# A change to a kernel

A Trainium2 kernel in raw Bass for eight cores. Each change is traced through the code before it is run; then its result is given, and at the end why.

## The inputs

From the reference program:

~~~python
kernel_name = 'mk_macaron_d1_jaxref_r2_fcdcc5'
_drawn_inputs = setup_inputs
def setup_inputs(seed: int=0):
    np.random.seed(seed)
    _w = jnp.asarray
    def _L0_attn_setup():
        import jax, jax.numpy as jnp
        import numpy as np
        import math
        B, T, D, H = (2, 1024, 512, 16)
        DH = D // H
        def _rope_tensor(t, dh):
            pos = jnp.arange(t, dtype=jnp.float32)
            angles = pos[:, None] / 10000.0 ** (jnp.arange(0, dh, 2, dtype=jnp.float32) / dh)
            rope = jnp.stack([jnp.cos(angles), jnp.sin(angles)], axis=-1).reshape(t, dh)
            return rope
        def _rotate(x):
            return jnp.stack([-x[..., 1::2], x[..., 0::2]], axis=-1).reshape(x.shape)
        key = jax.random.key(seed)
        k1, k2, k3 = jax.random.split(key, 3)
        x = jax.random.normal(k1, (B, T, D), dtype=jnp.float32)
        Wqkv = jax.random.normal(k2, (3 * D, D), dtype=jnp.float32) * 0.02
        bqkv = jnp.zeros((3 * D,), dtype=jnp.float32)
        Wproj = jax.random.normal(k3, (D, D), dtype=jnp.float32) * 0.02
        bproj = jnp.zeros((D,), dtype=jnp.float32)
        return {'x': x, 'Wqkv': Wqkv, 'bqkv': bqkv, 'Wproj': Wproj, 'bproj': bproj}
    _L0_attn_in = _L0_attn_setup()
    def _L0_ffn_setup():
        import jax, jax.numpy as jnp
        import numpy as np
        D_MODEL = 512
        M = 64
        INNER = 16
        key = jax.random.key(seed)
        ks = jax.random.split(key, 9)
        def init(k, shape, fan_in):
            bound = 1.0 / np.sqrt(fan_in)
            return jax.random.uniform(k, shape, jnp.float32, -bound, bound)
        x = jax.random.normal(ks[0], (16, 2048, D_MODEL), dtype=jnp.float32)
        Win = init(ks[1], (D_MODEL, M), D_MODEL)
        bin_ = init(ks[2], (M,), D_MODEL)
        W1 = init(ks[3], (M, INNER), 1)
        b1 = init(ks[4], (M, INNER), 1)
        W2 = init(ks[5], (M, INNER), INNER)
        b2 = init(ks[6], (M,), INNER)
        Wout = init(ks[7], (M, D_MODEL), M)
        bout = init(ks[8], (D_MODEL,), M)
        return {'x': x, 'Win': Win, 'bin_': bin_, 'W1': W1, 'b1': b1, 'W2': W2, 'b2': b2, 'Wout': Wout, 'bout': bout}
    _L0_ffn_in = _L0_ffn_setup()
    _d = {'L0_attn_x': _L0_attn_in['x'], 'L0_attn_Wqkv': _L0_attn_in['Wqkv'], 'L0_attn_bqkv': _L0_attn_in['bqkv'], 'L0_attn_Wproj': _L0_attn_in['Wproj'], 'L0_attn_bproj': _L0_attn_in['bproj'], 'L0_ffn_Win': _L0_ffn_in['Win'], 'L0_ffn_bin_': _L0_ffn_in['bin_'], 'L0_ffn_W1': _L0_ffn_in['W1'], 'L0_ffn_b1': _L0_ffn_in['b1'], 'L0_ffn_W2': _L0_ffn_in['W2'], 'L0_ffn_b2': _L0_ffn_in['b2'], 'L0_ffn_Wout': _L0_ffn_in['Wout'], 'L0_ffn_bout': _L0_ffn_in['bout']}
    _x0 = _d['L0_attn_x']
    _d['L0_attn_x'] = jax.random.normal(jax.random.fold_in(jax.random.key(seed), 1), (4, 2048, 512), dtype=_x0.dtype)
    del _x0
    return _d
def setup_inputs(seed=0):
    import zlib
    import numpy as np
    out = dict(_drawn_inputs(seed))
    spreads = {'L0_attn_bqkv': (0.0, 0.1), 'L0_attn_bproj': (0.0, 0.1)}
    factors = {'L0_ffn_bin_': 8.0}
    for name, (base, spread) in spreads.items():
        noise = np.random.default_rng([zlib.crc32(name.encode()), seed]).standard_normal(out[name].shape)
        drawn = base * np.exp(spread * noise) if base else spread * noise
        out[name] = jnp.asarray(drawn.astype(out[name].dtype))
    for name, factor in factors.items():
        out[name] = (out[name] * factor).astype(out[name].dtype)
    return out
~~~

## The kernel

This version passes the check below. Parts that the changes do not touch are left out, as marked.

~~~python
from contextlib import ExitStack
import numpy as np
import concourse.bass as bass
from concourse import mybir
F32 = mybir.dt.float32
F32R = mybir.dt.float32r
BF16 = mybir.dt.bfloat16
ALU = mybir.AluOpType
ACT = mybir.ActivationFunctionType
AX_X = mybir.AxisListType.X
P = 128
B, S, D, H = 4, 2048, 512, 16
DH = D // H
CORES = 8
PARTNERS = CORES // B
M, INNER = 64, 16
KC = D // P
GT = 4
GTOK = GT * P
OWN = S // PARTNERS
KG = S // GTOK
QG = OWN // GTOK
HG = 4
NHG = H // HG
NE = M * INNER // P
EPS = 1e-5
MASK = -3.0e38
# ... lines 28 to 31 left out
OWN_TILES = tuple(range(0, GT, PARTNERS))
# ... lines 33 to 35 left out
TURNED_SLOTS, PARTS_SLOTS = 2, 2
# ... lines 37 to 42 left out
class FirstClock:
# ... lines 44 to 50 left out
    def hold(self, engine, ready, time):
        self.now[engine] = max(self.now[engine], ready) + time
        return self.now[engine] + self.HOP
    def bank(self, kind):
# ... lines 55 to 74 left out
    def start(self, g, x):
        if x[0] not in self.TENSOR:
            return self.needs(g, x) if x[0] == "stats" else -1.0 if self.needs(g, x) < 1e8 else 1e9
        b = self.bank(x[0])
        return max(self.needs(g, x), self.banks[b][self.uses[b] % 2])
    def take(self, g, x):
        kind, *n = x
        if kind in self.TENSOR:
            b = self.bank(kind)
            slot = self.uses[b] % 2
            done = self.hold("pe", self.start(g, x), self.TENSOR[kind])
            self.uses[b] += 1
            if kind in ("turn", "s", "turn_qk", "hidden", "inner"):
                done = self.hold("act", done, 0.5)
            if kind not in ("hidden", "inner"):
                done = self.hold("dve", done, 1.2 if kind == "ffn" else 0.6)
            self.banks[b][slot] = done
        elif kind == "stats":
            done = self.hold("dve", self.needs(g, x), 3.6 if n == [0] else 1.6)
        elif kind == "norm":
            done = self.hold("dve", self.hold("act", self.needs(g, x), 0.4), 2.2)
        else:
            own = n[0] in OWN_TILES
            done = self.hold("dve", self.hold("pool", self.needs(g, x), 4.9 if own else 2.5), 1.1 if own else 0.6)
# ... lines 99 to 117 left out
def norms_and_projections(nc, sem, small, ps, w, x_in_all, x_mid, q_t, k_t, v_all):
    steps = first_steps()
    turns = [(g, *x) for g, x in steps if x[0] == "turn"]
    turn_at = {x: n for n, x in enumerate(turns)}
    f_uses, q_uses = F_USES, Q_USES
    f_owner = ["dve" if x[0] in ("s", "ffn") else "act" for x in f_uses]
    ident, sel, win, b_in, w1, b1, w2, b2, w_out, ident_bf, masks_bf = (small[n] for n in (
        "ident", "sel", "win", "b_in", "w1", "b1", "w2", "b2", "w_out", "ident_bf", "masks_bf"))
    stats, mean_var, var_eps, std, rstd = (small[n] for n in ("stats", "mean_var", "var_eps", "std", "rstd"))
    with ExitStack() as ctx:
        def sb(n, shape, dt=F32):
            return ctx.enter_context(nc.sbuf_tensor("f_" + n, shape, dt))
        hid = sb("hid", [P, NE, GTOK])
        inner = sb("inner", [P, GTOK])
        s_parts = sb("s_parts", [P, GTOK], F32R)
        xn = sb("xn", [P, 2, GT, D])
        x_sb = sb("x_sb", [P, 2, GT, D])
        assert HG * (S + OWN) <= (NE + 2) * GTOK + 4 * GT * D
        w_mm = sb("w_mm", [P, 2, KC, 3 * D], F32R)
# ... lines 137 to 143 stand in the diff
        products = sb("products", [P, 2, 2 * D])
        qk_parts = sb("qk_parts", [P, PARTS_SLOTS, 2, GTOK], F32R)
        sel32 = products[:, 0, :].rearrange("p (e q) -> p e q", e=NE)
        win32 = products[:, 1, 0:KC * P].rearrange("p (k m) -> p k m", k=KC)
        ps_t, ps_f, ps_q, ps_r = (ps[:, 2 * n:2 * n + 2, :] for n in range(4))
        weights_in, ident_in, win_in, sel_in = sem("weights_in"), sem("ident_in"), sem("win_in"), sem("sel_in")
        bias_in, masks_in, win_high, win_low = sem("bias_in"), sem("masks_in"), sem("win_high"), sem("win_low")
        sel_set = sem("sel_set")
        w_mm_in = [sem("w_mm_in%d" % kc) for kc in range(KC)]
        w_mm_high, w_mm_low, masks_set = sem("w_mm_high"), sem("w_mm_low"), sem("masks_set")
        first_x_in = [sem("first_x_in%d" % j) for j in range(GT)]
        x_in = [sem("x_in0"), sem("x_in1")]
        x_out = [sem("x_out0"), sem("x_out1")]
        ticks, std_done, xn_done = ([sem(name + str(n)) for n in range(2)] for name in ("ticks", "std_done", "xn_done"))
        t_done, t_first, t_free = sem("t_done"), sem("t_first"), sem("t_free")
        f_done, s_first = sem("f_done"), sem("s_first")
# ... lines 160 to 182 left out
        def sync_part(sp, load_first_operands):
            def tokens(g):
                return bass.ds(g * GTOK, GTOK)
# ... lines 186 to 207 left out
            sp.dma_start(masks32[:, :, :], w["masks"]).then_inc(masks_in, 16)
            load_rope(0, 0)
            load_rope(1, 1)
            def store_qk(g, some):
                for h in some:
                    tile, half = TURNED[h]
                    at_tokens = bass.ds(GTOK * g + P * tile if half else P * (GT * g + tile) // PARTNERS, P)
# ... lines 215 to 235 left out
            def store_x(g):
                _, slot = slot_of(g)
                wait_f_taken(sp, g, ("ffn", GT - 1))
                rows = bass.ds(g * GTOK // PARTNERS, GTOK // PARTNERS)
                sp.dma_start(x_mid[rows, :].rearrange("(j p) d -> p j d", p=P), x_sb[:, slot, ::PARTNERS, :])\
# ... lines 241 to 254 left out
        def gpsimd_part(pool):
            def rotate(g, j):
# ... lines 257 to 262 left out
                for n in range(0 if j in OWN_TILES else 1, 2):
                    src = qkv[:, j, n * D:n * D + D].rearrange("p (h t i) -> p h t i", h=H, t=2)
                    for m in range(2):
                        table = rope[:, slot, j, n, m, :].rearrange("p (t i) -> p t i", t=2).unsqueeze(1)
                        dst = products[:, m, n * D:n * D + D].rearrange("p (h t i) -> p h t i", h=H, t=2)
                        pool.tensor_tensor(dst, src if m == 0 else src[:, :, ::-1, :],
                                           table.broadcast_to([P, H, 2, DH // 2]), ALU.mult).then_inc(rope_mul, 1)
# ... lines 270 to 281 left out
        def tensor_part(pe, beside):
# ... lines 283 to 287 left out
            def turn(g, n, kc):
# ... lines 289 to 292 left out
                for j in range(GT):
                    mm = pe.transpose(ps_t[:, use % 2, P * j:P * j + P], xn[:, n, j, P * kc:P * kc + P], ident[:, :])
                mm.then_inc(t_done, 1)
            def inputs(g):
# ... lines 297 to 300 left out
                for kc in range(KC):
                    for w_part, x_part in SPLITS:
                        mm = pe.matmul(ps_f[:, use % 2, :], win[:, w_part, kc, :], xt[:, 0, x_part, kc, :],
                                       start=kc == 0 and (w_part, x_part) == SPLITS[0],
                                       stop=kc == KC - 1 and (w_part, x_part) == SPLITS[-1])
                mm.then_inc(f_done, 1)
# ... lines 307 to 314 left out
            def inner_out(g):
# ... lines 316 to 319 left out
                for j in range(NE):
                    lane = slice(DH * (j % 4), DH * (j % 4) + DH)
                    mm = pe.matmul(ps_f[lane, use % 2, :], w2[:, j, :], hid[:, j, :], start=j < 4, stop=j >= NE - 4)
                mm.then_inc(f_done, 1)
# ... lines 324 to 330 left out
            def project(g, j, n):
# ... lines 332 to 336 left out
                for kc in range(KC):
                    for x_part, w_part in SPLITS:
                        mm = pe.matmul(ps_q[:, use % 2, :], xt[:, 1, x_part, kc, P * j:P * j + P],
# ... lines 340 to 342 left out
                mm.then_inc(q_done, 1)
            def turn_heads(g, h):
# ... lines 345 to 348 left out
                for hg in range(NHG):
                    mm = pe.transpose(ps_r[:, h % 2, P * hg:P * hg + P],
                                      turned_in[:, tile % TURNED_SLOTS, D * half + P * hg:D * half + P * hg + P],
                                      ident[:, :])
                mm.then_inc(r_done, 1)
# ... lines 354 to 359 left out
        def scalar_part(act, beside):
# ... lines 361 to 368 left out
            def masks():
                act.wait_ge(masks_in, 16)
                act.copy(ident_bf[:, :], ident[:, :]).then_inc(masks_set, 1)
                act.copy(masks_bf[:, :, :], masks32[:, :, :]).then_inc(masks_set, 1)
# ... lines 373 to 407 left out
            for n, (g, (kind, *x)) in enumerate(steps):
# ... lines 409 to 413 left out
                if g == 0 and (kind, *x) == ("norm", 1):
                    masks()
        def vector_part(dve, beside):
# ... lines 417 to 422 left out
            def statistics(g, n):
# ... lines 424 to 438 left out
                dve.tensor_scalar(var_eps[:, n, :], mean_var[:, n, :, 1], EPS, None, ALU.add).then_inc(ticks[n], 1)
            def norm(g, n):
# ... lines 441 to 444 left out
                dve.reciprocal(rstd[:, n, 0, :], std[:, n, :]).then_inc(ticks[n], 1)
                tick(STAT_TICKS + 1)
                dve.tensor_tensor(rstd[:, n, 1, :], rstd[:, n, 0, :], rstd[:, n, 0, :], ALU.mult).then_inc(ticks[n], 1)
                tick(STAT_TICKS + 2)
                dve.tensor_tensor(rstd[:, n, 2, :], rstd[:, n, 1, :], var_eps[:, n, :], ALU.mult).then_inc(ticks[n], 1)
                tick(STAT_TICKS + 3)
                dve.tensor_scalar(rstd[:, n, 1, :], rstd[:, n, 2, :], -0.5, 1.5, ALU.mult, ALU.add).then_inc(ticks[n], 1)
                tick(STAT_TICKS + 4)
                dve.tensor_tensor(rstd[:, n, 3, :], rstd[:, n, 0, :], rstd[:, n, 1, :], ALU.mult).then_inc(ticks[n], 1)
                tick(STAT_TICKS + 5)
                for j in range(GT):
                    dve.tensor_scalar(xn[:, n, j, :], x_sb[:, slot, j, :], mean_var[:, n, j, 0:1], rstd[:, n, 3, j:j + 1],
# ... lines 457 to 462 left out
            def inputs(g):
# ... lines 464 to 466 left out
                dve.scalar_tensor_tensor(out=s_parts[M:P, :], in0=ps_f[M:P, use % 2, :], scalar=b_in[M:P, 0:1],
                                         in1=s_parts[M:P, :].bitcast(F32), op0=ALU.add, op1=ALU.subtract)\
                   .then_inc(f_free["dve"], 1)
            def ffn(g, j):
# ... lines 471 to 473 left out
                dve.scalar_tensor_tensor(out=x_sb[:, slot, j, :], in0=ps_f[:, use % 2, :], scalar=0.5,
                                         in1=x_sb[:, slot, j, :], op0=ALU.mult, op1=ALU.add)\
# ... lines 476 to 479 left out
            def project(g, j, n):
# ... lines 481 to 485 left out
                dve.tensor_tensor(qkv[:, j, D * n:D * n + D], ps_q[:, use % 2, :], bias[:, D * n:D * n + D],
                                  ALU.add).then_inc(q_free, 1)
            def rotate(g, j):
                dve.wait_ge(rope_mul, g * MULS_THROUGH[-1] + MULS_THROUGH[j])
                before = j - TURNED_SLOTS
                dve.wait_ge(r_done, g * HALVES + R_DONE_CREDIT + TURNED_THROUGH[before]
                            - (HALVES if before < 0 else 0))
                some = slice(0 if j in OWN_TILES else D, 2 * D)
                dve.tensor_tensor(turned_in[:, j % TURNED_SLOTS, some], products[:, 0, some], products[:, 1, some],
                                  ALU.add)\
# ... lines 496 to 530 left out
        def masks_ready(eng):
# ... lines 532 to 537 left out
        return {"steps": steps, "sync": sync_part, "gpsimd": gpsimd_part, "tensor": tensor_part, "scalar": scalar_part,
                "vector": vector_part, "projected": projected, "normalised": normalised, "rotated": rotated,
                "values_stored": values_stored, "heads_stored": heads_stored, "masks_ready": masks_ready,
                "banks_free": banks_free, "stored": stored}
M_BANKS, ST_BANKS = (0, 1, 2), (3, 4, 5)
Y_BANK, DEN_BANK = 6, 7
PROB_SLOTS, SUM_SLOTS = 4, 2
# ... lines 545 to 547 left out
ONES_ROWS = 2
Q_ROWS = 3 * DH + ONES_ROWS
KEY_TILES = PARTNERS * GT
UNITS = [(hg, g) for hg in range(NHG) for g in range(QG)]
FT = 2
FTOK = FT * P
FG = OWN // FTOK
PAIRED = (0, P)
def first_query(g, t):
    return P * max(0, t // PARTNERS - GT * g)
def off_diagonal(g, t):
    return t // PARTNERS < GT * g
# ... lines 560 to 565 left out
def sum_groups(g):
    full = [t for t in tiles_of(g) if off_diagonal(g, t)]
    return [full[i:i + QUAD] for i in range(0, len(full), QUAD)] + [
        [t, t + 1] for t in tiles_of(g) if not off_diagonal(g, t) and t % PARTNERS == 0 and first_query(g, t) in PAIRED]
def chunks_of(g, r):
    return (GT * g + r) // PARTNERS + 1
def chunk_width(g, r, c):
    return PARTNERS * P * ((GT * g + r) % PARTNERS + 1) if c == chunks_of(g, r) - 1 else GTOK
def max_steps():
    out, small, due, chunks = [], [], [], 0
    for n, (hg, g) in enumerate(UNITS):
# ... lines 577 to 579 left out
        for h in range(HG):
            for r in range(GT):
                for c in range(chunks_of(g, r)):
# ... lines 583 to 591 left out
def main_steps():
    tiles = [(hg, g, t) for hg, g in UNITS for t in tiles_of(g)]
    out = []
    for n in range(len(tiles) + 1):
        if n < len(tiles):
            hg, g, t = tiles[n]
            out += [("st", hg, g, t, h) for h in range(HG)]
            out += [("add", hg, g, t) for some in sum_groups(g) if t in some[1:]]
# ... lines 600 to 613 left out
def tensor_time(step):
    whole = {"st": 0.22, "pv": 0.92, "den": 0.92, "sum": 0.92}.get(step[0], 0.0)
    return whole * (GTOK - first_query(*step[2:4])) / GTOK if whole else 0.0
def attention(nc, sem, steps, before, consts, ps, w, q_t, k_t, v_all, yt_all, memory):
    count, nth = {}, {}
    for x in steps:
        kind = adder(*x[1:3]) if x[0] == "add" else {"chunk": "top", "rows": "top"}.get(x[0])
# ... lines 621 to 627 left out
    group_of = {(hg, g, t): (hg, g, some[0]) for hg, g in UNITS for some in sum_groups(g) for t in some}
    groups = [(x[1], x[2], x[3]) for x in steps if x[0] == "sum"]
    group_order = sorted(groups, key=lambda x: tile_at[x])
    slot_of_group = {x: n % SUM_SLOTS for n, x in enumerate(group_order)}
    assert groups == group_order
    unit_at = {u: n for n, u in enumerate(UNITS)}
    row_order = [x[1:] for x in steps if x[0] == "negate"]
    row_slot = {x: n % 2 for n, x in enumerate(row_order)}
    den_first, den_last, sums_before = {}, {}, {}
    n_sums = 0
    for x in steps:
        n_sums += x[0] == "sum"
        if x[0] in ("sum", "den"):
            den_first.setdefault((x[1], x[2]), x)
            den_last[x[1], x[2]] = x
        elif x[0] == "take":
            sums_before[x] = n_sums
    q_sb, k_sb, v_sb, probs, sums, y_den = (memory[n] for n in ("q_sb", "k_sb", "v_sb", "probs", "sums", "y_den"))
    ident, ident_bf, masks_bf, ones = (consts[n] for n in ("ident", "ident_bf", "masks_bf", "ones"))
    chunk_max, neg_max, neg_parts = (consts[n] for n in ("chunk_max", "neg_max", "neg_parts"))
    ones_set = sem("ones_set")
    qk_in = [[sem("qk_in%d_%d" % (a, g)) for g in range(QG)] for a in range(2)]
    v_in = [[sem("v_in%d_%d" % (a, g)) for g in range(QG)] for a in range(2)]
    scored, max_free, rows_taken = sem("scored"), sem("max_free"), sem("rows_taken")
    negated, high_done, rows_ready = sem("negated"), sem("high_done"), sem("rows_ready")
    st_done, exp_done, sums_used = sem("st_done"), sem("exp_done"), sem("sums_used")
    adds_done = {engine: sem("adds_done_" + engine) for engine in ("gpsimd", "vector")}
    tile_used = sem("tile_used")
    y_taken, inverted = sem("y_taken"), sem("inverted")
    y_done, last_y_done = sem("y_done"), sem("last_y_done")
    y_out = [sem("y_out0"), sem("y_out1")]
    ROWS_SET = {(0, 0): 2, (0, 1): 3, (1, 0): 4}
    def operand_wait(eng, hg, g):
        eng.wait_ge(qk_in[hg % 2][g], (hg // 2 + 1) * 6 * 16)
    def wait_adds(eng, hg, g, t):
        eng.wait_ge(adds_done[adder(hg, g)], nth[adder(hg, g), hg, g, t])
    def add_through(x):
        some = next(s for s in sum_groups(x[1]) if x[2] in s)
        return x[0], x[1], max(x[2], some[1])
# ... lines 667 to 672 left out
    def max_banks_free(eng):
        eng.wait_ge(max_free, count["chunk"])
# ... lines 675 to 678 left out
    def load_qk(sp, hg, g):
        a = hg % 2
        for tile, source, parts, n_tok in ((k_sb[a], k_t, (0, 1, 0), S // QG), (q_sb[a], q_t, (0, 0, 1), GTOK)):
            for n, part in enumerate(parts):
                src = source[hg, part, :, bass.ds(g * n_tok, n_tok)]
                sp.dma_start(tile[DH * n:DH * n + DH, :, g * n_tok:g * n_tok + n_tok].bitcast(F32),
# ... lines 685 to 690 left out
    def load_first_operands(sp):
        before["normalised"](sp)
        before["heads_stored"](sp, KG // QG)
        load_qk(sp, 0, 0)
    def sync_part(sp, load_last_weights):
        before["projected"](sp)
        before["values_stored"](sp, KG // QG)
        load_v(sp, 0, 0)
        before["stored"](sp)
# ... lines 700 to 709 left out
        for hg, g in UNITS:
# ... lines 711 to 717 left out
    def gpsimd_start(pool):
        pool.memset(ones[:, :], 1.0).then_inc(ones_set, 1)
        before["normalised"](pool)
        for g in range(QG):
            pool.wait_ge(ones_set, 1 + g)
            keys = slice(g * S // QG, (g + 1) * S // QG)
            pool.memset(k_sb[0][3 * DH:Q_ROWS, :, keys].bitcast(F32), 1.0).then_inc(ones_set, 1)
        before["projected"](pool)
        pool.wait_ge(ones_set, 1 + QG)
        pool.memset(k_sb[1][3 * DH:Q_ROWS, :, :].bitcast(F32), 1.0).then_inc(ones_set, 1)
        pool.wait_ge(ones_set, 2 + QG)
        before["stored"](pool)
    def add(eng, hg, g, t):
# ... lines 731 to 733 left out
        c0 = first_query(g, t)
        out = sums[:, slot_of_group[first], :, c0:]
        if t == some[1]:
# ... lines 737 to 739 left out
            source = probs[:, tile_at[hg, g, t - 1] % PROB_SLOTS, :, c0:]
# ... lines 741 to 744 left out
        eng.tensor_tensor(out, source, probs[:, tile_at[x] % PROB_SLOTS, :, c0:], ALU.add)\
           .then_inc(adds_done[adder(hg, g)], 1)
    def divide(eng, hg, g, first):
        n = unit_at[hg, g]
        end = next(e for f, e in pieces_of(hg) if f == first)
        eng.wait_ge(inverted, nth["invert", hg, g, end - 1])
        y = y_den[:, n % 2, 0, P * first:P * end]
        eng.tensor_tensor(y, y, y_den[:, n % 2, 1, P * first:P * end], ALU.mult)\
           .then_inc(last_y_done if hg == NHG - 1 else y_done, 1)
    def wait_max_bank(pe, n):
        if n >= len(M_BANKS):
            user = top_kind[n - len(M_BANKS)]
            pe.wait_ge(max_free if user[0] == "chunk" else rows_taken, nth[user])
    def chunk(pe, hg, g, h, r, c):
        n, a = nth["top", hg, g, h, r, c] - 1, hg % 2
        if h == 0 and r == 0 and c == 0:
            operand_wait(pe, hg, g)
        if n == 0:
# ... lines 763 to 776 stand in the diff
        wait_max_bank(pe, n)
        pe.wait_ge(rows_ready, nth["low", hg, g, h])
        for r in range(GT):
            mm = pe.transpose(ps[0:ONES_ROWS, M_BANKS[n % len(M_BANKS)], P * r:P * r + P],
                              neg_parts[:, row_slot[hg, g, h], r, :], ident[:, :])
        mm.then_inc(scored, 1)
    def scores_t(pe, hg, g, t, h):
        n, a = nth["st", hg, g, t, h] - 1, hg % 2
        if n == 0:
            before["banks_free"](pe)
        if t == 0 and h == 0 and (hg, g) in ROWS_SET:
            pe.wait_ge(ones_set, ROWS_SET[hg, g])
        if t == 0:
            pe.wait_ge(rows_taken, nth["rows", hg, g, h])
        if n >= len(ST_BANKS):
            pe.wait_ge(exp_done, n - len(ST_BANKS) + 1)
        c0, diagonal = first_query(g, t), not off_diagonal(g, t)
        out = ps[:, ST_BANKS[n % len(ST_BANKS)], :]
        mm = pe.matmul(out[:, c0:GTOK], k_sb[a][:, h, P * t:P * t + P], q_sb[a][:, h, GTOK * g + c0:GTOK * g + GTOK],
# ... lines 796 to 802 stand in the diff
        x, a = (hg, g, t), hg % 2
        if t == 0:
            for half in range(g + 1):
                pe.wait_ge(v_in[a][half], (hg // 2 + 1) * 16)
            if unit_at[hg, g] > 0:
                of = UNITS[unit_at[hg, g] - 1]
                pe.wait_ge(y_taken, nth["take", *of])
        pe.wait_ge(exp_done, nth["st", hg, g, t, HG - 1])
        c0 = first_query(g, t)
        for h in range(HG):
            lane = slice(DH * h, DH * h + DH)
            mm = pe.matmul(ps[lane, Y_BANK, c0:GTOK], v_sb[a][:, t, lane], probs[:, tile_at[x] % PROB_SLOTS, h, c0:GTOK],
                           start=t == 0, stop=t == tiles_of(g)[-1])
        if x in group_of:
            mm.then_inc(tile_used, 1)
    def denominators(pe, kind, hg, g, t):
        x = (hg, g, t)
        c0 = first_query(g, t)
# ... lines 821 to 827 left out
        for h in range(HG):
            mm = pe.matmul(ps[DH * h:DH * h + DH, DEN_BANK, c0:GTOK], ones[:, :], source[:, h, c0:GTOK],
                           start=step == den_first[hg, g], stop=step == den_last[hg, g])
        mm.then_inc(sums_used if kind == "sum" else tile_used, 1)
# ... lines 832 to 842 left out
    def scalar_step(act, kind, *x):
        if kind == "rows":
# ... lines 845 to 847 left out
            act.copy(q_sb[hg % 2][3 * DH:Q_ROWS, h, GTOK * g:GTOK * g + GTOK],
                     ps[0:ONES_ROWS, M_BANKS[n % len(M_BANKS)], :]).then_inc(rows_taken, 1)
        elif kind == "st":
# ... lines 851 to 857 left out
            c0 = first_query(g, t)
            if n == 0:
                before["projected"](act)
                before["rotated"](act)
            act.wait_ge(st_done, n + 1)
            act.activation(probs[:, tile % PROB_SLOTS, h, c0:GTOK], ps[:, ST_BANKS[n % len(ST_BANKS)], c0:GTOK], ACT.Exp)\
               .then_inc(exp_done, 1)
        elif kind == "take":
            hg, g = x
            n = unit_at[x]
            act.wait_ge(tile_used, tile_at[hg, g, tiles_of(g)[-1]] + 1)
            act.wait_ge(sums_used, sums_before[kind, *x])
            if n >= 2:
                act.wait_ge(y_out[n % 2], 16 * (n // 2))
            act.copy(y_den[:, n % 2, 0, :], ps[:, Y_BANK, :])
            act.copy(y_den[:, n % 2, 1, :], ps[:, DEN_BANK, :]).then_inc(y_taken, 1)
    def vector_step(dve, kind, *x):
        if kind == "chunk":
# ... lines 876 to 884 stand in the diff
            dve.wait_ge(max_free, nth["chunk", hg, g, h, GT - 1, chunks_of(g, GT - 1) - 1])
            for r in range(0, GT, PARTNERS):
                some = slice(r, r + PARTNERS)
                dve.tensor_reduce(neg_max[:, slot, some], chunk_max[:, slot, some, 0:chunks_of(g, r)], AX_X, ALU.max,
                                  negate=True).then_inc(negated, 1)
        elif kind == "high":
            slot = row_slot[x]
            dve.wait_ge(negated, nth["negate", *x] * (GT // PARTNERS))
            dve.tensor_copy(neg_parts[:, slot, :, 0].bitcast(F32R), neg_max[:, slot, :]).then_inc(high_done, 1)
        elif kind == "low":
            slot = row_slot[x]
            dve.wait_ge(high_done, nth["high", *x])
            dve.tensor_tensor(neg_parts[:, slot, :, 1].bitcast(F32R), neg_max[:, slot, :], neg_parts[:, slot, :, 0],
                              ALU.subtract).then_inc(rows_ready, 1)
        elif kind == "invert":
            hg, g, r = x
# ... lines 901 to 905 left out
    return {"sync": sync_part, "load_first_operands": load_first_operands, "gpsimd_start": gpsimd_start,
            "add": add, "divide": divide, "tensor_step": tensor_step,
# ... lines 908 to 915 left out
ROWS_OF, TURNED_OF = (0, 0, 0, 1), (0, 1, 0, 2)
# ... lines 917 to 932 left out
class Clock:
# ... lines 934 to 936 left out
    def __init__(self):
        self.now = dict.fromkeys(("pe", "act", "dve", "pool"), 0.0)
        self.done = {}
        self.max_banks = [0.0] * len(M_BANKS)
# ... lines 941 to 946 left out
    def hold(self, engine, ready, time):
        start = max(self.now[engine], ready)
        self.now[engine] = start + time
        return start + time + self.HOP
# ... lines 951 to 955 left out
    def ready(self, x):
# ... lines 957 to 959 left out
        if kind == "chunk":
            ready = self.max_banks[self.tops % len(M_BANKS)]
# ... lines 962 to 973 left out
        if kind == "rows":
            return max(self.max_banks[self.tops % len(M_BANKS)], self.at("low", *x[1:]))
# ... lines 976 to 985 left out
        if kind == "sum":
            some = next(s for s in sum_groups(x[2]) if x[3] in s)
            return self.at("add", x[1], x[2], some[-1])
# ... lines 989 to 1003 left out
            elif kind == "inner":
                needs = [("hidden", f, NE - 1)]
            else:
                needs = [("inner", f)]
            n = had_before(ROWS_OF if kind == "hidden" else TURNED_OF, f)
            if n is not None and kind in ("turn", "inputs", "hidden", "inner"):
                needs.append({"turn": ("inputs", n), "inputs": ("hidden", n, NE - 1), "hidden": ("inner", n),
                              "inner": ("out", n, FT - 1)}[kind])
            ready = max([ready] + [self.done.get(y, 1e9) for y in needs])
            return ready
        return None
    def take(self, x):
        kind = x[0]
        done = None
        if kind == "chunk":
# ... lines 1019 to 1026 stand in the diff
        elif kind == "rows":
            n = self.tops % len(M_BANKS)
            ready = self.ready(x)
            self.tops += 1
            pe = self.hold("pe", ready, 0.25)
            done = self.max_banks[n] = self.hold("act", pe, 0.5)
        elif kind == "st":
            hg, g, t, h = x[1:]
            width = GTOK - first_query(g, t)
            n = self.sts % len(ST_BANKS)
            ready = self.ready(x)
            self.sts += 1
            pe = self.hold("pe", ready, width / 2370.0 + (0 if off_diagonal(g, t) else 0.06))
            if h == 0:
                self.slot_of[x[1:4]] = self.tiles % PROB_SLOTS
                self.tiles += 1
            done = self.st_banks[n] = self.hold("act", max(pe, self.slots[self.slot_of[x[1:4]]]), 0.05 + width / 1200.0)
        elif kind == "add":
# ... lines 1045 to 1051 left out
            columns = HG * (GTOK - first_query(g, t))
            if adder(hg, g) == "vector":
                done = self.hold("dve", ready, 0.1 + columns / 960.0)
            else:
                done = self.hold("pool", ready, 0.1 + columns / 456.0)
            for tile in (t, t - 1):
                self.slots[self.slot_of[hg, g, tile]] = max(self.slots[self.slot_of[hg, g, tile]], done)
        elif kind in ("pv", "sum", "den"):
            time = tensor_time(x)
            done = self.hold("pe", self.ready(x), time)
# ... lines 1062 to 1066 left out
        elif kind == "take":
            done = self.hold("act", self.now["pe"], 0.96)
        elif kind == "invert":
            done = self.hold("dve", self.at("take", *x[1:3]), 0.87)
        elif kind == "divide":
            end = next(e for f, e in pieces_of(x[1]) if f == x[3])
            last = x[1] == NHG - 1
            done = self.hold("dve" if last else "pool", self.at("invert", *x[1:3], end - 1), 0.35 if last else 1.25)
        elif kind == "w_proj":
            done = self.hold("pool", self.hold("act", 0.0, 0.48), 1.25)
        elif kind == "split":
            done = self.hold("pool", self.hold("act", 0.0, 0.48), 1.25)
        elif kind == "last_split":
            f = x[1]
            ready = self.at("divide", NHG - 1, f // EARLY_FROM, FT * (f % EARLY_FROM))
            done = self.hold("dve", self.hold("act", ready, 0.27), 0.35)
        elif kind == "bias":
            done = self.hold("pool", 0.0, 2.5)
        elif kind == "stats":
            done = self.hold("dve", self.at("proj", x[1], FT - 1), 1.8)
        elif kind == "norm":
            done = self.hold("dve", self.hold("act", self.at("stats", x[1]), 0.3), 1.9)
        elif kind in FINAL_TENSOR_TIME:
            bank = self.final_bank(x)
# ... lines 1091 to 1093 left out
            pe = self.hold("pe", ready, FINAL_TENSOR_TIME[kind])
            if kind in ("turn", "inputs"):
                done = self.hold("dve", self.hold("act", pe, 0.27), 0.33)
            else:
                done = self.hold("act" if kind in ("hidden", "inner") else "dve", pe, 0.35 if kind == "hidden" else 0.6)
            self.final_banks[bank] = done
        self.done[x] = done
    def ready_for_bank(self, x):
        return self.max_banks[(self.tops - 1) % len(M_BANKS)]
# ... lines 1103 to 1155 left out
def projection_and_last(nc, sem, att, steps, consts, ps, w, x_mid, yt_all, y_den, memory, out):
# ... lines 1157 to 1166 left out
    bank_of, before = {}, {}
    last_in, turn_of = {}, {}
    for x in uses:
# ... lines 1170 to 1172 left out
        before[x] = last_in.get(bank_of[x])
        last_in[bank_of[x]] = x
    behind_main = next(x for x in uses if bank_of[x] > M_BANKS[-1])
    ident, sel, win, b_in, w1, b1, w2, b2, w_out = (consts[n] for n in (
        "ident", "sel", "win", "b_in", "w1", "b1", "w2", "b2", "w_out"))
    stats, mean_var, var_eps, std, rstd = (consts[n] for n in ("stats", "mean_var", "var_eps", "std", "rstd"))
# ... lines 1179 to 1206 left out
    def load_x(sp, n):
        sp.dma_start(x_sb[n][:, :, :], x_mid[bass.ds(n * GTOK, GTOK), :].rearrange("(j p) d -> p j d", p=P))\
# ... lines 1209 to 1223 left out
    def gpsimd_step(pool, kind, *x):
# ... lines 1225 to 1236 left out
        elif kind == "bias":
# ... lines 1238 to 1240 left out
            for j in range(FT):
                n, tile = place(f, j)
                pool.tensor_tensor(x_sb[n][:, tile, :], x_sb[n][:, tile, :], bias[:, :], ALU.add).then_inc(x_biased, 1)
    def tensor_step(pe, kind, *x):
# ... lines 1245 to 1253 left out
        if before[step]:
            taken_from(pe, before[step])
        bank = ps[:, bank_of[step], :]
        if kind in ("early", "proj"):
# ... lines 1258 to 1260 left out
            for hg in some:
# ... lines 1262 to 1265 left out
                for y_part, w_part in SPLITS:
                    mm = pe.matmul(bank[:, :], (y_high, y_low)[y_part][n][:, hg, P * tile:P * tile + P],
                                   w_proj[:, w_part, hg, :], start=hg == some[0] and (y_part, w_part) == SPLITS[0],
                                   stop=hg == some[-1] and (y_part, w_part) == SPLITS[-1])
        elif kind == "turn":
# ... lines 1271 to 1273 left out
            for j in range(FT):
                mm = pe.transpose(bank[:, P * j:P * j + P], xn[ROWS_OF[f]][:, j, P * kc:P * kc + P], ident[:, :])
        elif kind == "inputs":
            taken_from(pe, ("turn", f, KC - 1))
            for kc in range(KC):
                for w_part, x_part in SPLITS:
                    mm = pe.matmul(bank[:, 0:FTOK], win[:, w_part, kc, :], xt[TURNED_OF[f]][:, x_part, kc, :],
                                   start=kc == 0 and (w_part, x_part) == SPLITS[0],
                                   stop=kc == KC - 1 and (w_part, x_part) == SPLITS[-1])
        elif kind == "hidden":
# ... lines 1284 to 1286 left out
            mm = pe.matmul(bank[:, 0:FTOK], sel[:, j, :], s_parts[TURNED_OF[f]][:, :], start=True, stop=True)
        elif kind == "inner":
            taken_from(pe, ("hidden", f, NE - 1))
            for j in range(NE):
                lane = slice(DH * (j % 4), DH * (j % 4) + DH)
                mm = pe.matmul(ps[lane, bank_of[step], 0:FTOK], w2[:, j, :], hid[ROWS_OF[f]][:, j, :], start=j < 4,
                               stop=j >= NE - 4)
        elif kind == "out":
# ... lines 1295 to 1297 left out
            mm = pe.matmul(bank[:, :], inner[TURNED_OF[f]][:, P * j:P * j + P], w_out[:, :], start=True, stop=True)
        mm.then_inc(used, 1)
    def scalar_step(act, kind, *x):
# ... lines 1301 to 1321 left out
        elif kind == "turn":
# ... lines 1323 to 1329 left out
            act.copy(xt[TURNED_OF[f]][:, 0, kc, :], ps[:, bank_of[step], 0:FTOK]).then_inc(turned_high, 1)
        elif kind == "inputs":
# ... lines 1332 to 1334 left out
            act.activation(s_parts[TURNED_OF[f]][:, :], ps[:, bank_of[step], 0:FTOK], ACT.Identity, bias=b_in[:, 0:1])\
               .then_inc(s_high, 1)
        elif kind == "hidden":
# ... lines 1338 to 1343 left out
            act.activation(hid[ROWS_OF[f]][:, j, :], ps[:, bank_of[step], 0:FTOK], ACT.Relu, bias=b1[:, j:j + 1],
                           scale=w1[:, j:j + 1]).then_inc(taken[True], 1)
        elif kind == "inner":
# ... lines 1347 to 1349 left out
            act.activation(inner[TURNED_OF[f]][:, :], ps[:, bank_of[step], 0:FTOK], ACT.Identity, bias=b2[:, 0:1])\
               .then_inc(taken[True], 1)
    def vector_step(dve, kind, *x):
# ... lines 1353 to 1357 left out
        if kind in ("early", "proj"):
# ... lines 1359 to 1365 left out
            dve.tensor_tensor(x_sb[n][:, tile, :], ps[:, bank_of[step], :], x_sb[n][:, tile, :], ALU.add)\
# ... lines 1367 to 1372 left out
        elif kind == "stats":
# ... lines 1374 to 1380 left out
            dve.tensor_scalar(var_eps[:, n, first:first + FT], mean_var[:, n, first:first + FT, 1], EPS, None, ALU.add)\
               .then_inc(ticks[f], 1)
        elif kind == "norm":
            base = FINAL_STAT_TICKS
            r = rstd[:, n, :, first:first + FT]
# ... lines 1386 to 1392 left out
            dve.tensor_scalar(r[:, 1, :], r[:, 2, :], -0.5, 1.5, ALU.mult, ALU.add).then_inc(ticks[f], 1)
# ... lines 1394 to 1400 left out
        elif kind == "turn":
# ... lines 1402 to 1404 left out
            dve.tensor_tensor(turned[:, 1, kc, :], ps[:, bank_of[step], 0:FTOK], turned[:, 0, kc, :].bitcast(F32),
                              ALU.subtract).then_inc(taken[False], 1)
        elif kind == "inputs":
            dve.wait_ge(s_high, nth[step])
            dve.scalar_tensor_tensor(out=s_parts[TURNED_OF[f]][M:P, :], in0=ps[M:P, bank_of[step], 0:FTOK],
                                     scalar=b_in[M:P, 0:1], in1=s_parts[TURNED_OF[f]][M:P, :].bitcast(F32), op0=ALU.add,
                                     op1=ALU.subtract).then_inc(taken[False], 1)
        elif kind == "out":
            j = x[1]
            used_by(dve, step)
            dve.scalar_tensor_tensor(out=x_sb[n][:, first + j, :], in0=ps[:, bank_of[step], :], scalar=0.5,
                                     in1=x_sb[n][:, first + j, :], op0=ALU.mult, op1=ALU.add).then_inc(taken[False], 1)
    return {"load_weights": load_weights, "sync": sync_part, "gpsimd_step": gpsimd_step, "tensor_step": tensor_step,
            "scalar_step": scalar_step, "vector_step": vector_step}
def macaron_block(nc, x, w, out):
    x_mid = nc.dram_tensor("x_mid", (OWN, D), F32).ap()
    q_t = nc.dram_tensor("q_t", (NHG, 2, P, OWN), F32).ap()
    k_t = nc.dram_tensor("k_t", (NHG, 2, P, S), F32).ap()
    v_all = nc.dram_tensor("v_all", (S, D), F32).ap()
    yt_all = nc.dram_tensor("yt_all", (QG, NHG, P, GTOK), F32).ap()
    with ExitStack() as ctx:
        def sem(name):
            return ctx.enter_context(nc.semaphore(name))
        def tensors(stack, **shapes):
            return {n: stack.enter_context(nc.sbuf_tensor("s_" + n, shape, dt)) for n, (shape, dt) in shapes.items()}
        consts = tensors(
# ... lines 1431 to 1437 stand in the diff
        first = norms_and_projections(nc, sem, consts, ps, w, x, x_mid, q_t, k_t, v_all)
        with ExitStack() as part:
            memory = {"q_sb": [], "k_sb": [], "v_sb": []}
            for a in range(2):
                t = tensors(part, **{"k%d" % a: ([Q_ROWS, HG, S], F32R), "q%d" % a: ([Q_ROWS, HG, OWN], F32R),
                                     "v%d" % a: ([P, S // P, P], F32)})
                for n in "kqv":
                    memory[n + "_sb"].append(t[n + "%d" % a])
            memory |= tensors(part, probs=([P, PROB_SLOTS, HG, GTOK], F32), sums=([P, SUM_SLOTS, HG, GTOK], F32),
                              y_den=([P, 2, 2, GTOK], F32))
            late = tensors(part, w_proj=([P, 2, KC, D], F32R), bias=([P, D], F32))
            with ExitStack() as stage:
                late |= tensors(stage, w_stage=([P, KC, D], F32))
            late |= tensors(part, y_low1=([P, NHG, GTOK], F32R))
        with ExitStack() as part:
            late |= tensors(part, y_high0=([P, NHG, GTOK], F32R), y_low0=([P, NHG, GTOK], F32R), x0=([P, GT, D], F32),
                            x1=([P, GT, D], F32), y_high1=([P, NHG, GTOK], F32R), xn0=([P, FT, D], F32),
# ... lines 1455 to 1463 left out
        att = attention(nc, sem, steps, first, consts, ps, w, q_t, k_t, v_all, yt_all, memory)
        last = projection_and_last(nc, sem, att, steps, consts, ps, w, x_mid, yt_all, memory["y_den"], late, out)
        beside, rest = beside_first(first["steps"], steps)
        with nc.Block() as block:
# ... lines 1468 to 1473 left out
            def _(pool):
                first["gpsimd"](pool)
                att["gpsimd_start"](pool)
                for kind, *x in steps:
                    if kind == "add" and adder(*x[:2]) == "gpsimd":
                        att["add"](pool, *x)
# ... lines 1480 to 1493 left out
            def vector_step(dve, kind, *x):
                if kind in ("chunk", "negate", "high", "low", "invert"):
                    att["vector_step"](dve, kind, *x)
                elif kind == "add" and adder(*x[:2]) == "vector":
                    att["add"](dve, *x)
# ... lines 1499 to 1512 left out
            @block.vector
            def _(dve):
                first["vector"](dve, lambda eng, n: [vector_step(eng, *x) for x in beside.get(n, [])])
                for x in rest:
                    vector_step(dve, *x)
def token_order(part):
    tokens = np.arange(S).reshape(S // (PARTNERS * P), P, PARTNERS).swapaxes(1, 2)
    return np.roll(tokens, -part, axis=1).reshape(S)
def constants():
    c = {"ident": np.eye(P, dtype=np.float32)}
    unit = np.arange(NE * P) // INNER
    c["sel"] = (np.arange(P)[:, None] % M == unit[None, :]).astype(np.float32).reshape(P, NE, P)
    return c
def core_constants(part):
    order = token_order(part)
# ... lines 1528 to 1534 stand in the diff
    own = np.concatenate([cos, sin], 1)
    other = np.concatenate([-(1 - cos), 1 - sin], 1)
    both = np.stack([own, other], 1)
    table = np.stack([both * np.float32(DH ** -0.5), both], 1).astype(np.float32)
    c["rope"] = table.reshape(S, 4 * DH)[order]
    return c
def kernel(L0_attn_x, L0_attn_Wqkv, L0_attn_bqkv, L0_attn_Wproj, L0_attn_bproj, L0_ffn_Win, L0_ffn_bin_, L0_ffn_W1,
           L0_ffn_b1, L0_ffn_W2, L0_ffn_b2, L0_ffn_Wout, L0_ffn_bout):
    import concourse.bacc as bacc
    from concourse.bass_utils import run_bass_kernel_spmd
    def heads(a):
        a = np.asarray(a).reshape((H, 3, DH) + np.asarray(a).shape[1:])
        qk = a[:, :2].reshape((H, 2, DH // 2, 2) + a.shape[3:])
        qk = np.moveaxis(qk, 3, 2).reshape((H, 2, DH) + a.shape[3:])
        return np.concatenate([qk, a[:, 2:]], 1).swapaxes(0, 1).reshape((3 * D,) + a.shape[3:])
    place = [DH * (m // 8 % 4) + 8 * (m // 32) + m % 8 for m in range(M)]
    w2 = np.zeros((P, NE, DH), np.float32)
    b2 = np.zeros((P, 1), np.float32)
    w_out = np.zeros((P, D), np.float32)
    for m in range(M):
        row = INNER * (m % 8)
        w2[row:row + INNER, m // 8, place[m] % DH] = np.asarray(L0_ffn_W2)[m]
        b2[place[m], 0] = np.asarray(L0_ffn_b2)[m]
        w_out[place[m]] = np.asarray(L0_ffn_Wout)[m]
    b2[DH // 2, 0] = 1.0
    w_out[DH // 2] = np.asarray(L0_ffn_bout)
    arrays = {
        "w_qkv": heads(L0_attn_Wqkv).T, "b_qkv": heads(L0_attn_bqkv),
        "w_proj": np.asarray(L0_attn_Wproj).T, "b_proj": np.asarray(L0_attn_bproj),
        "w_in": np.asarray(L0_ffn_Win),
        "b_in": np.concatenate([np.asarray(L0_ffn_bin_)] * 2).reshape(P, 1),
        "w1": np.asarray(L0_ffn_W1).reshape(NE, P).T, "b1": np.asarray(L0_ffn_b1).reshape(NE, P).T,
        "w2": w2, "b2": b2, "w_out": w_out, **constants(),
    }
    x = np.asarray(L0_attn_x)
    per_part = [core_constants(part) for part in range(PARTNERS)]
    in_maps = []
    for core in range(CORES):
# ... lines 1573 to 1579 stand in the diff
    result = run_bass_kernel_spmd(nc, in_maps, core_ids=list(range(CORES)))
    parts = np.stack([np.asarray(r["out"]) for r in result.results]).reshape(B, PARTNERS, OWN, D)
    return parts.swapaxes(1, 2).reshape(B, S, D)
~~~

## The check

Each version is built for the chip and then run in the instruction-level simulator with its race detector on. The run must end, and the outputs must be finite and agree with the reference within bounds. A version can fail by a data race, a semaphore race, a deadlock, NaN or inf, wrong values, a read of memory that it has not written, or a refusal by the build. The simulator fills memory that was never written with NaN and refuses most reads of bytes that still belong to an earlier tile. The race detector takes semaphore waits and drains, with what follows from them, as order. Queue order serves between TensorE's matmuls and transposes, except in the row-tile case below; on another engine it does not order a compute instruction's write after an earlier compute instruction's read, whatever the distance. It also counts as data races, when nothing orders them, two engines on one PSUM bank and 32-partition quadrant, reads included; two matmuls from different row tiles of one tiling mode into one bank and quadrant; and two Pool instructions in which different Q7 cores both read or both write the same 16 partitions, the cores being counted from each operand's start partition. A wait on an engine's compute instruction covers its earlier compute instructions. Most reads of SBUF or PSUM bytes last written under another tensor's name are refused, padding included.

## Change 1, to the kernel above

~~~diff
--- before.py
+++ after.py
@@ -137,7 +137,7 @@
         xt = sb("xt", [P, 2, 2, KC, GTOK], F32R)
         bias = sb("bias", [P, 3 * D])
         rope = sb("rope", [P, 2, GT, 2, 2, DH])
-        masks32 = sb("masks32", [P, 2, PARTNERS * P])
+        masks32 = sb("masks32", [P, 3, PARTNERS * P])
         qkv = sb("qkv", [P, GT, 3 * D])
         stage = qkv
         turned_in = sb("turned_in", [P, TURNED_SLOTS, 2 * D])
@@ -763,14 +763,11 @@
             before["normalised"](pe)
             before["masks_ready"](pe)
         wait_max_bank(pe, n)
-        width, diagonal = chunk_width(g, r, c), c == chunks_of(g, r) - 1
+        width = chunk_width(g, r, c)
         bank = ps[:, M_BANKS[n % len(M_BANKS)], :]
         row = GTOK * g + P * r
         mm = pe.matmul(bank[:, 0:width], q_sb[a][0:3 * DH, h, row:row + P],
-                       k_sb[a][0:3 * DH, h, GTOK * c:GTOK * c + width], start=True, stop=not diagonal)
-        if diagonal:
-            mm = pe.matmul(bank[:, width - PARTNERS * P:width], ident_bf[:, :], masks_bf[:, 0, :],
-                           start=False, stop=True)
+                       k_sb[a][0:3 * DH, h, GTOK * c:GTOK * c + width], start=True, stop=True)
         mm.then_inc(scored, 1)
     def rows(pe, hg, g, h):
         n = nth["top", hg, g, h] - 1
@@ -796,7 +793,7 @@
                        start=True, stop=not diagonal)
         if diagonal:
             partner = t % PARTNERS
-            mm = pe.matmul(out[:, c0:c0 + P], ident_bf[:, :], masks_bf[:, 1, P * partner:P * partner + P],
+            mm = pe.matmul(out[:, c0:c0 + P], ident_bf[:, :], masks_bf[:, 2, P * partner:P * partner + P],
                            start=False, stop=True)
         mm.then_inc(st_done, 1)
     def products(pe, hg, g, t):
@@ -876,9 +873,17 @@
             hg, g, h, r, c = x
             n = nth["top", *x] - 1
             dve.wait_ge(scored, n + 1)
-            dve.tensor_reduce(chunk_max[:, row_slot[hg, g, h], r, c:c + 1],
-                              ps[:, M_BANKS[n % len(M_BANKS)], 0:chunk_width(g, r, c)], AX_X, ALU.max)\
-               .then_inc(max_free, 1)
+            width = chunk_width(g, r, c)
+            scores = ps[:, M_BANKS[n % len(M_BANKS)], 0:width]
+            largest = chunk_max[:, row_slot[hg, g, h], r, c:c + 1]
+            if c == chunks_of(g, r) - 1:
+                if n == 0:
+                    before["masks_ready"](dve)
+                mask = masks_bf[:, 0:2, :].rearrange("p a k -> p (a k)")
+                dve.tensor_tensor_reduce(scores, scores, mask[:, GTOK - width:GTOK], 1.0, MASK,
+                                         ALU.add, ALU.max, largest).then_inc(max_free, 1)
+            else:
+                dve.tensor_reduce(largest, scores, AX_X, ALU.max).then_inc(max_free, 1)
         elif kind == "negate":
             hg, g, h = x
             slot = row_slot[x]
@@ -1019,8 +1024,7 @@
             width = chunk_width(*x[2:3], *x[4:6])
             n = self.tops % len(M_BANKS)
             self.tops += 1
-            masked = x[5] == chunks_of(x[2], x[4]) - 1
-            pe = self.hold("pe", self.ready_for_bank(x), width / 2370.0 + (0.11 if masked else 0))
+            pe = self.hold("pe", self.ready_for_bank(x), width / 2370.0)
             done = self.max_banks[n] = self.hold("dve", pe, 0.07 + width / 960.0)
         elif kind in ("negate", "high", "low"):
             done = self.hold("dve", self.now["dve"], 0.2 if kind == "negate" else 0.1)
@@ -1431,7 +1435,7 @@
             ctx, ident=([P, P], F32), sel=([P, NE, P], F32R), win=([P, 2, KC, P], F32R), b_in=([P, 1], F32),
             w1=([P, NE], F32), b1=([P, NE], F32), w2=([P, NE, DH], F32), b2=([P, 1], F32), w_out=([P, D], F32),
             stats=([P, 2, GT, 6], F32), mean_var=([P, 2, GT, 2], F32), var_eps=([P, 2, GT], F32), std=([P, 2, GT], F32),
-            rstd=([P, 2, 4, GT], F32), ident_bf=([P, P], BF16), masks_bf=([P, 2, PARTNERS * P], BF16),
+            rstd=([P, 2, 4, GT], F32), ident_bf=([P, P], BF16), masks_bf=([P, 3, PARTNERS * P], BF16),
             ones=([P, DH], F32), chunk_max=([P, 2, GT, KG], F32),
             neg_max=([P, 2, GT], F32), neg_parts=([P, 2, GT, ONES_ROWS], F32))
         ps = ctx.enter_context(nc.psum_tensor("ps", [P, 8, GTOK], F32))
@@ -1528,7 +1532,7 @@
     block = order[:PARTNERS * P]
     allowed = block[None, :] <= block[:P, None]
     by_key = allowed.reshape(P, PARTNERS, P).transpose(2, 1, 0).reshape(P, PARTNERS * P)
-    c = {"masks": np.where(np.stack([allowed, by_key], 1), 0.0, MASK).astype(np.float32)}
+    c = {"masks": np.where(np.stack([np.ones_like(allowed), allowed, by_key], 1), 0.0, MASK).astype(np.float32)}
     angles = np.arange(S, dtype=np.float32)[:, None] / np.float32(10000.0) ** (
         np.arange(0, DH, 2, dtype=np.float32) / np.float32(DH))
     cos, sin = np.cos(angles), np.sin(angles)
@@ -1573,7 +1577,7 @@
         batch, part = divmod(core, PARTNERS)
         own = {"x": x[batch][token_order(part)], **per_part[part]}
         in_maps.append({"in_" + k: np.ascontiguousarray(v) for k, v in {**arrays, **own}.items()})
-    nc = bacc.Bacc("TRN2", target_bir_lowering=False, num_devices=CORES)
+    nc = bacc.Bacc("TRN2", target_bir_lowering=False, num_devices=CORES, dynamic_dma_scratch_size=4096)
     aps = {k[3:]: nc.dram_tensor(k, v.shape, F32, kind="ExternalInput").ap() for k, v in in_maps[0].items()}
     out = nc.dram_tensor("out", (OWN, D), F32, kind="ExternalOutput").ap()
     macaron_block(nc, aps["x"], aps, out)
~~~

### Trace

1. The hunks in order.
 - `masks32` goes from 2 to 3 planes, [P,3,256] fp32, +1024 B per partition. Everything allocated after it in the first part moves up 1024 B.
 - `chunk` on PE loses the mask matmul and writes banks 0..2 with one matmul, `start=True, stop=True`.
 - `scores_t` takes the key mask from plane 2 instead of 1.
 - `vector_step` "chunk": the last chunk uses `tensor_tensor_reduce` in place on the PSUM bank with planes 0:2 of `masks_bf`. Other chunks keep `tensor_reduce`.
 - The clock drops 0.11 from masked chunks on PE.
 - `masks_bf` goes to 3 planes, +512 B.
 - Host masks become ones, `allowed`, `by_key`.
 - `Bacc` gets `dynamic_dma_scratch_size=4096`.

2. Host data. `allowed` is [128,256] and `by_key` is [128,256]. `np.stack([np.ones_like(allowed), allowed, by_key], 1)` is [128,3,256], and plane 0 is all True, so it holds 0.0. The DRAM tensor takes its shape from the array. `sp.dma_start(masks32[:, :, :], w["masks"])` then matches, and `act.copy(masks_bf[:, :, :], masks32[:, :, :])` writes all three planes. -3e38 is within bf16's range.

3. Do the indices pick the right mask? The flattened planes 0:2 are columns 0..255 zero and 256..511 `allowed`. First chunk g=0, r=0, c=0: `chunks_of` = 1, so it is the last chunk. Width is 256*(0%2+1) = 256, and the slice 256:512 is `allowed`. For r=1: chunks 1, width 512, slice 0:512, zeros then `allowed`. The old matmul added the mask at `width-256:width`, the same columns. For g=1, r=3: 7//2+1 = 4 chunks. c=0..2 are plain and of width 512; c=3 has width 256*(7%2+1) = 512 and is masked in its last 256 columns. These are the same sums as before, now formed in fp32 on DVE.

4. Values. Each row admits its own key, so the maximum comes from a real score. score + -3e38 stays finite, and the seed `MASK` loses to any real score. The op order is ADD then MAX, with scale 1.0. `chunk_max` gets [P,1] in fp32. The Trainium skill does not print the argument order of this builder. The call reads out, two inputs, scale, seed, two ops, accumulator, which agrees in kind with every operand passed.

5. Is the new operand set legal? VectorE may take one tensor input from PSUM, and a PSUM write must be of a 4-byte dtype: `scores` is the only PSUM input, the output is fp32, and the mask is bf16 in SBUF. Both inputs start at partition 0, so there is no quadrant mismatch. Reading and writing the same elements in place at equal index has no partial overlap, and a PSUM operand excludes the two-port modes.

6. Bank ordering. DVE now writes the bank as well as reading it. It does so after `dve.wait_ge(scored, n + 1)`, and the next PE user waits in `wait_max_bank` for `max_free` ≥ nth of the chunk three tops back. That increment sits on the new instruction, so it covers both the read and the write. For top 3, the user is top 0 with nth = 1, and the wait passes only after DVE is done. The "rows" transposes go through the same wait.

7. `chunk_max` readers: `negate` waits `max_free` up to the row's last chunk, and every branch increments `max_free` once. Counts are unchanged. Slot reuse of `chunk_max` two rows later has the same waits as before.

8. `masks_bf` read by DVE: a new reader on a new engine. The only writer is ACT. At n == 0, which is (0,0,0,0,0) if that chunk heads the top order, `before["masks_ready"](dve)` is called inside the masked branch. That chunk is masked by step 3. Independently, PE calls `masks_ready` at n == 0 before its matmul, and `scored` carries that order on. The body of `masks_ready` is left out, but it takes an engine and PE relies on it for the same bytes.

9. `scores_t` plane 2 at `P*partner` is `by_key`, previously plane 1. PE removed code: no wait went with the mask matmul. `diagonal` is no longer used in `chunk`. A start/stop group of one matmul is complete.

10. Space, first part, in bytes: hid 16384, inner 2048, s_parts 2048, xn 16384, x_sb 16384, w_mm 49152, xt 32768, bias 6144, rope 4096, masks32 3072, qkv 24576, turned_in 8192, products 8192, qk_parts 8192: 197632. Constants with 32-byte padding were 13984 and are now 14496. The sum is 212128.

11. Space, attention part: two of k 32768, q 16384, v 8192 = 114688; probs 32768; sums 16384; y_den 8192; w_proj 16384; bias 2048; then w_stage or y_low1 8192: 198656. With constants, 213152. With a 16 KiB scratch the limit is about 212,800, so this would be a few hundred over. With 4096 it is about 225,100, which fits. The scratch argument therefore answers exactly this need. The scratch serves SWDGE descriptors, and the printed DMAs are all issued by `sp`. The third stack is partly unprinted.

12. Does the 1024 B shift expose new overlays? Offsets from the shared base: masks32 145408..148480, qkv ..173056, turned_in ..181248, products ..189440, qk_parts ..197632. Attention: probs end at 147456, sums at 163840, y_den at 172032, w_proj at 188416, bias at 190464. New pairs:
 - sums over masks32's plane 2. ACT read that early. The adds consume `probs` tiles whose exps ACT completes later, so a wait on such an exp covers the copy; the add's waits are left out.
 - w_proj over the tail of qkv (V of j=3). SP calls `before["stored"](sp)` ahead of the lines left out, where the late weights are apparently loaded. What `stored` counts is left out.
 - bias over the tail of products. Products feed the rotated heads, whose stores lie behind `stored`.
 Tensors before masks32 keep their relative places, so k0 and q0 overlap what they did.

13. Clock change: shorter PE times may reorder `steps`, but all engines follow one list with counts derived from it. `assert groups == group_order` guards sums. Nothing printed depends on the removed 0.11.

14. Weighing. No fault follows from the printed lines. The riskiest new access is DVE's in-place write of a PSUM bank that PE reuses, closed by `max_free` on that instruction and by `wait_max_bank`. Next come the shifted overlay of w_proj on qkv, which rests on `stored`, and the space total, which rests on the scratch argument. The forecast is a pass.

Verdict before the run: it passes the check (chance of passing: 79 in 100).

### Result

The version passed the check. It also gave the right result on a Trainium2 chip.

## Why change 1 passed

A near version failed with a data race:

~~~text
RaceCondition: Single-core race (core 0)
WRITE(s_masked_scores) without proper synchronization with prior op WRITE(s_masked_scores) which is DVE instruction #268, but this WRITE is only synchronized with DVE instructions through #264.
[cut]
~~~

From that version to this one:

~~~diff
--- before.py
+++ after.py
@@ -645,6 +645,5 @@
     q_sb, k_sb, v_sb, probs, sums, y_den = (memory[n] for n in ("q_sb", "k_sb", "v_sb", "probs", "sums", "y_den"))
     ident, ident_bf, masks_bf, ones = (consts[n] for n in ("ident", "ident_bf", "masks_bf", "ones"))
-    chunk_max, neg_max, neg_parts, masked_scores = (consts[n] for n in (
-        "chunk_max", "neg_max", "neg_parts", "masked_scores"))
+    chunk_max, neg_max, neg_parts = (consts[n] for n in ("chunk_max", "neg_max", "neg_parts"))
     ones_set = sem("ones_set")
     qk_in = [[sem("qk_in%d_%d" % (a, g)) for g in range(QG)] for a in range(2)]
@@ -882,5 +881,5 @@
                     before["masks_ready"](dve)
                 mask = masks_bf[:, 0:2, :].rearrange("p a k -> p (a k)")
-                dve.tensor_tensor_reduce(masked_scores[:, 0:width], scores, mask[:, GTOK - width:GTOK], 1.0, MASK,
+                dve.tensor_tensor_reduce(scores, scores, mask[:, GTOK - width:GTOK], 1.0, MASK,
                                          ALU.add, ALU.max, largest).then_inc(max_free, 1)
             else:
@@ -1438,5 +1437,4 @@
             stats=([P, 2, GT, 6], F32), mean_var=([P, 2, GT, 2], F32), var_eps=([P, 2, GT], F32), std=([P, 2, GT], F32),
             rstd=([P, 2, 4, GT], F32), ident_bf=([P, P], BF16), masks_bf=([P, 3, PARTNERS * P], BF16),
-            masked_scores=([P, GTOK], BF16),
             ones=([P, DH], F32), chunk_max=([P, 2, GT, KG], F32),
             neg_max=([P, 2, GT], F32), neg_parts=([P, 2, GT, ONES_ROWS], F32))
~~~

It could most easily have broken at the new elementwise output, because `tensor_tensor_reduce` must write the whole masked row somewhere. Here it writes `scores`, the PSUM bank it has just read. Write n goes to bank n % 3. Its `dve.wait_ge(scored, n + 1)` covers PE's matmul n, which passed `wait_max_bank`. That wait takes the `max_free` (or `rows_taken`) of top n-3, the bank's last user, so two DVE writes to one bank are ordered through PE. PE's next `start=True` overwrites what DVE left.

The near version wrote `masked_scores[:, 0:width]`, one SBUF tensor of `GTOK` columns for every masked chunk. At g=0 each head has six chunks, of which four are masked: r=0 and r=1 (c=0) follow each other directly, and the masked c=1 chunks of r=2 and r=3 each come one plain chunk after the masked chunk before. The bank chain orders write n only behind top n-3, so it does not cover a masked write n-1 or n-2. The message says this: a write to `s_masked_scores` is ordered with DVE only through #264, while #268 wrote the same bytes. Which chunks those ids are is not printed; neighbouring masked chunks are likely.

The deciding rule comes from the check and the message: on VectorE, queue order alone does not order a write behind an earlier read or write of the same bytes; only waits and drains, with what follows from them, do.

The constants and the attention part, 213152 B together, fit only because of `dynamic_dma_scratch_size=4096`; the 16 KiB scratch would leave about 212,800 B.

The trace in hindsight. Step 6 decided it: `max_free` sits on the instruction that both reads and writes the bank, and `wait_max_bank` passes only after it. The step speaks of PE's reuse; the same chain orders DVE's own earlier write, which is the near version's fault.

Step 13, "Nothing printed depends on the removed 0.11", is false as worded: `pe` feeds the printed `done = self.max_banks[n] = self.hold("dve", pe, 0.07 + width / 960.0)`. The counts hold regardless. The totals in steps 10 and 11 and the offsets in step 12 recount correctly.

Steps 8 (`masks_ready`) and 12 (add waits, `stored`) rested on left-out lines. The pass settles the argument order of step 4, the space and, for the checker, the shifted overlays.

To carry over. When a reduction on VectorE gains a full-width output, check which wait orders each write of that output after the previous write to the same bytes: a PSUM bank already handed back by a semaphore carries that order, a single SBUF scratch shared by all chunks does not.
